# A change to a kernel

A Trainium2 kernel in raw Bass. Each change is traced through the code before it is run; then its result is given, and at the end why.

## The inputs

From the reference program:

~~~python
kernel_name = 'mk_prb_d1_jaxref_r4_a3a1dd'
~~~

The reference program's inputs, by name, type and shape:

~~~text
L0_attn_x: float32 [2, 2048, 256]
L0_attn_Wqk_t: float32 [256, 256]
L0_attn_Wv_t: float32 [256, 256]
L0_attn_Wo_t: float32 [256, 256]
L0_attn_tau_t: float32 [16, 1, 1]
L0_attn_Wqk_c: float32 [256, 256]
L0_attn_Wv_c: float32 [256, 256]
L0_attn_Wo_c: float32 [256, 256]
L0_attn_tau_c: float32 [8, 1, 1]
L0_attn_ln1_w: float32 [256]
L0_attn_ln1_b: float32 [256]
L0_attn_ln2_w: float32 [256]
L0_attn_ln2_b: float32 [256]
L0_attn_gamma1: float32 [256]
L0_attn_gamma2: float32 [256]
L0_ffn_router_W: float32 [256, 8]
L0_ffn_router_b: float32 [8]
L0_ffn_W1: float32 [8, 256, 1024]
L0_ffn_b1: float32 [8, 1024]
L0_ffn_W2: float32 [8, 1024, 256]
L0_ffn_b2: float32 [8, 256]
~~~

## The kernel

This version passes the check below. Parts that the changes do not touch are left out, as marked.

~~~python
from contextlib import ExitStack
import numpy as np
import concourse.bass as bass
from concourse import mybir
F32 = mybir.dt.float32
F32R = mybir.dt.float32r
I32 = mybir.dt.int32
U32 = mybir.dt.uint32
ALU = mybir.AluOpType
ACT = mybir.ActivationFunctionType
AX = mybir.AxisListType
P = 128
EPS = 1e-5
def at_least(eng, sem, value):
    if isinstance(value, int) and value <= 0:
        return
    eng.wait_ge(sem, value)
def apart(eng):
    eng.nop(nofuse=True)
def build(nc, x, Wqk_t, Wv_t, Wo_t, tau_t, Wqk_c, Wv_c, Wo_c, tau_c, ln1_w, ln1_b, ln2_w, ln2_b,
          gamma1, gamma2, router_W, router_b, W1, b1, W2, b2, out):
    NB, S, D = x.shape
    H = tau_t.shape[0]
    CH = tau_c.shape[0]
    DH = D // H
    CD = D // CH
    NE, _, F = W1.shape
    KC = D // P
    FC = F // P
    TOK = NB * S
    TILES = TOK // P
    TB = S // P
    GT = 4
    GROUPS = TILES // GT
    GN = GT * P
    GB = GROUPS // NB
    HC = P // DH
    SLOT_TILES = (TOK - NE) // P + NE
# ... lines 39 to 51 left out
    with ExitStack() as ctx:
        def sb(name, shape, dt=F32):
            return ctx.enter_context(nc.sbuf_tensor(name, shape, dt))
        def sem(name):
            return ctx.enter_context(nc.semaphore(name))
        ps = ctx.enter_context(nc.psum_tensor("ps", [P, 8, 512], F32))
        XNW = sb("XNW", [P, 3 * 2 * KC * F])
        XN = XNW[:, 0:TILES * D].rearrange("p (t d) -> p t d", t=TILES)
        XN_REST = XNW[:, TILES * D:]
        shared = sb("shared", [P, TILES * D])
        Vflat = sb("V", [P, NB * TB * D])
        V = Vflat[:, :].rearrange("p (b m h d) -> p b m h d", b=NB, m=TB, h=H)
        V_rows = Vflat[:, :].rearrange("p (b t n) -> p b t n", b=NB, t=TB)
        AT = Vflat[:, :].rearrange("p (b c n) -> p b c n", b=NB, c=KC)
        YG = shared[:, :].rearrange("p (t d) -> p t d", t=TILES)
        ident = sb("ident", [P, P])
        early = sb("early", [P, 3 * KC * D])
        wo = sb("wo", [P, KC, D])
        wqkc = sb("wqkc", [P, KC, D])
        woc = sb("woc", [P, KC, D])
# ... lines 72 to 79 stand in the diff
        tauc = sb("tauc", [P, KC])
        ones = sb("ones", [P, P])
        blockones = sb("blockones", [P, P])
        diag = sb("diag", [P, CD])
        gate = sb("gate", [P, TILES])
        pos_u = sb("pos_u", [P, TILES], U32)
        emap = sb("emap", [1, SLOT_TILES], I32)
        nhalf = sb("nhalf", [P, 2, GT])
        mv1 = sb("mv1", [P, 2, GT, 2])
        st1 = sb("st1", [P, 2, GT, 6])
        vv = sb("vv", [P, 2, 2, GT])
        ve1 = vv[:, :, 0]
        rs1 = sb("rs1", [P, 2, GT])
        rs_all = sb("rs_all", [P, 2, TILES])
        nmr = sb("nmr", [P, 2, GT])
# ... lines 95 to 102 left out
        def views(area):
            at = [0]
            def take(shape, dt=F32):
                n = int(np.prod(shape))
                words = n if dt == F32 else n // 2
                v = area[:, at[0]:at[0] + words]
                at[0] += words
                assert at[0] <= area.shape[1], at[0]
                if dt != F32:
                    v = v.bitcast(dt)
                if len(shape) > 1:
                    names = "abcdef"[:len(shape)]
                    v = v.rearrange("p (" + " ".join(names) + ") -> p " + " ".join(names),
                                    **{k: s for k, s in zip(names, shape)})
                return v
            return take
        DEEP = 4
        probs = views(shared[:, :])([DEEP, S])
        take = views(shared[:, :])
# ... lines 122 to 127 left out
        take = views(early[:, :])
# ... lines 129 to 131 left out
        take = views(early[:, :])
        xs = take([3, D])
        b2s = take([3, D])
        take = views(work[:, :])
# ... lines 136 to 175 left out
        late_loaded = sem("late_loaded")
# ... lines 177 to 226 left out
        HALF = P // 2
        AUX = 3 * DH
        ROWS = AUX + 4
# ... lines 230 to 233 left out
        def fill_stack(sp, i, hh):
            r0 = i * 2 * DH + hh * DH
            w = w_parts[:, bass.ds(i * 2 + hh, 1), :].rearrange("c h n -> (c h) n")
            for r in range(2):
                at = r * HALF
                for k, part in enumerate((0, 0, 1)):
                    sp.dma_start(stat_raw[at + k * DH:at + (k + 1) * DH, hh], q_parts[part, bass.ds(r0, DH), :]
                                 ).then_inc(stack_loaded[hh], 16)
                for k, part in enumerate((0, 1, 0)):
                    sp.dma_start(mov_raw[at + k * DH:at + (k + 1) * DH, hh].rearrange("d (k n) -> d k n", k=2),
                                 q_parts[part, bass.ds(r0, DH), :].rearrange("d (k r n) -> d r k n", r=2, k=2)[:, r]
                                 ).then_inc(stack_loaded[hh], 16)
                sp.dma_start(stat_raw[at + AUX + 2:at + AUX + 4, hh], w).then_inc(stack_loaded[hh], 16)
                sp.dma_start(mov_raw[at + AUX:at + AUX + 2, hh].rearrange("d (k n) -> d k n", k=2),
                             w.rearrange("d (k r n) -> d r k n", r=2, k=2)[:, r]).then_inc(stack_loaded[hh], 16)
        def fill_v(i, hh):
            head = 2 * i + hh
            nc.gpsimd.tensor_tensor(Vh[:, hh, :, 0:DH], V[:, bass.ds(head // H, 1), :, bass.ds(head % H, 1)]
                                    .rearrange("p b m h d -> p (b h m) d"),
# ... lines 253 to 259 stand in the diff
                def load_x(G, par):
                    at_least(sp, xn_ready, G - 1)
                    at_least(sp, z_ready, G - 1)
                    sp.dma_start(xg[:, par], xt[:, bass.ds(G * GT, GT), :]).then_inc(xload[par], 16)
                def keep(G, par):
                    sp.wait_ge(xn_ready, G + 1)
                    sp.dma_start(XN[:, bass.ds(G * GT, GT), :], xng[:, par]).then_inc(xn_kept[par], 16)
                    sp.dma_start(xn_rows[:, bass.ds(G * GT, GT), :], xng[:, par]).then_inc(xn_kept[par], 16)
                def store_q(G, par):
                    b, tok = G // GB, (G % GB) * GN
                    sp.wait_ge(q_split, G + 1)
                    for part in range(2):
                        sp.dma_start(q_parts[part, bass.ds(b * D, D), bass.ds(tok, GN)]
# ... lines 273 to 281 left out
                def const(dst, src):
                    sp.dma_start(dst, src).then_inc(const_loaded, 16)
# ... lines 284 to 324 left out
            def _(pool):
# ... lines 326 to 373 left out
                pool.wait_ge(v_taken, 2 * GB)
# ... lines 375 to 377 left out
            def _(dve):
                def stats_x(G, par):
# ... lines 380 to 393 left out
                    nc.vector.tensor_scalar(vv[:, par, 1], mv1[:, par, :, 1], 1.0 + EPS, EPS * EPS,
                                            ALU.mult, ALU.add).then_inc(var1_ready, 1)
# ... lines 396 to 406 left out
                def back(G, par):
                    dve.wait_ge(q_taken, 2 * G + 2)
                    at_least(dve, q_stored[par], 2 * 16 * (G // 2))
                    nc.vector.scalar_tensor_tensor(qr, qf, SPLIT, qf, ALU.mult, ALU.subtract).then_inc(rest_ready, 1)
# ... lines 411 to 414 left out
                    nc.vector.tensor_tensor(qp[:, par, 1], qf, qp[:, par, 0], ALU.subtract).then_inc(q_split, 1)
                def back_w(G, par):
                    rows = slice(0, 64)
# ... lines 418 to 426 left out
                    nc.vector.tensor_tensor(w[:, 1], wf[rows], w[:, 0], ALU.subtract).then_inc(w_split, 1)
# ... lines 428 to 438 left out
                nc.vector.tensor_scalar(tau_e[:, :], tau_e[:, :], 2.0 * QK_SCALE, None, ALU.mult).then_inc(scales_made, 1)
# ... lines 440 to 448 left out
                nc.vector.tensor_tensor(rinv, rinv, rs_all[:, 0], ALU.mult).then_inc(rinv_step, 1)
                dve.wait_ge(rinv_step, 2)
                dve.wait_ge(router_done, GROUPS)
                nc.vector.tensor_tensor(lg, ps[:, 2, 0:TILES * NE].rearrange("p (t e) -> p t e", e=NE),
                                        rinv.unsqueeze(2).broadcast_to([P, TILES, NE]), ALU.mult).then_inc(rinv_step, 1)
# ... lines 454 to 459 left out
            def _(act):
                def make_xn(G, par):
                    act.wait_ge(neg_mean_ready, G + 1)
                    at_least(act, xn_kept[par], 32 * (G // 2))
                    for t in range(GT):
                        last = nc.scalar.activation(xng[:, par, t], xg[:, par, t], ACT.Identity,
                                                    bias=nmr[:, par, t:t + 1],
                                                    scale=rs_all[:, 0, bass.ds(G * GT + t, 1)])
                    last.then_inc(xn_ready, 1)
                def take_turned(G, par, k):
# ... lines 470 to 472 left out
                    nc.scalar.copy(zT[:, par, k], ps[:, k]).then_inc(tr_taken, 1)
                def take_q(G, par):
                    for M in range(KC):
                        act.wait_ge(q_ready, 2 * G + M + 1)
# ... lines 477 to 487 left out
                def take_w(G, par):
                    act.wait_ge(w_ready, G + 1)
                    at_least(act, w_split, G)
                    nc.scalar.copy(wf[0:64], ps[0:64, 7]).then_inc(w_taken, 1)
# ... lines 492 to 514 left out
                nc.scalar.copy(bv[:, :], ps[:, 7, D:2 * D]).then_inc(weights_scaled, 1)
# ... lines 516 to 524 left out
                nc.scalar.copy(b1T, ps[:, 0, 0:NE * FC]).then_inc(b1_copied, 1)
                nc.scalar.copy(wvcT[:, :, :], ps[:, 1].rearrange("p (a b) -> p a b", a=KC))
            @block.tensor
            def _(pe):
                def turn(G, par, k):
                    if k == 0:
                        pe.wait_ge(z_ready, G + 1)
                    at_least(pe, tr_taken, 2 * (G - 1) + k + 1)
                    for t in range(GT):
                        last = nc.tensor.transpose(ps[:, k, t * P:(t + 1) * P],
                                                   zg[:, par, t, k * P:(k + 1) * P], ident[:, :])
                    last.then_inc(tr_ready, 1)
# ... lines 537 to 613 left out
        PAIRS = NB * H // 2
        STEPS = 2 * TB
        FIRST = PAIRS - SLOT_TILES // 3
# ... lines 617 to 634 left out
        y_stored = [sem(f"y_stored{k}") for k in range(3)]
# ... lines 636 to 638 left out
        def expert_plan():
            rounds = [[] for _ in range(ROUNDS)]
            for tt in range(3):
                at = 5 * tt
# ... lines 643 to 655 left out
        def bank(k):
# ... lines 657 to 667 left out
        def store_y(i, tt):
            n = 3 * (i - FIRST) + tt
            nc.gpsimd.wait_ge(y_taken, n + 1)
            nc.gpsimd.dma_start(y_slots[bass.ds(n * P, P), :], ysb[:, tt]).then_inc(y_stored[tt], 16)
        def load_xn(tt):
            nc.sync.wait_ge(y_taken, 3 * (PAIRS - 1 - FIRST) + tt + 1)
            for G in HOMES[tt]:
                at = slice(G * GT, (G + 1) * GT)
                nc.sync.dma_start(XN[:, at], xn_rows[:, at]).then_inc(xn_back[tt], 16)
# ... lines 677 to 681 left out
        def norm_o(i, hh):
# ... lines 683 to 687 left out
            nc.vector.tensor_tensor(o[:, :, 0:DH], o[:, :, 0:DH], rec.unsqueeze(2).broadcast_to([P, TB, DH]),
                                    ALU.mult).then_inc(o_scaled, 1)
# ... lines 690 to 692 left out
        with nc.Block() as block:
            @block.sync
            def _(sp):
# ... lines 696 to 698 left out
                def load_tile(i, tt):
                    n = 3 * (i - FIRST) + tt
                    at_least(sp, y_taken, n - 2)
                    e = sp.value_load(emap[0:1, bass.ds(n, 1)], min_val=0, max_val=NE - 1)
                    def get(dst, src):
                        sp.dma_start(dst, src).then_inc(tile_loaded[tt], 16)
                    get(xs[:, tt], x_slots[bass.ds(n * P, P), :])
                    get(w1s[:, tt], W1[bass.ds(e, 1)].rearrange("e (c p) f -> p (e c) f", p=P))
                    get(b1s[:, tt], b1_cols[bass.ds(e, 1)].rearrange("e p c -> (e p) c"))
                    get(w2s[:, tt], W2[bass.ds(e, 1)].rearrange("e (c p) n -> p (e c) n", p=P))
                    get(b2s[:, tt], b2[bass.ds(e, 1), :].broadcast_to([P, D]))
                sp.wait_ge(zero_made, 1)
                sp.dma_start(x_slots.rearrange("(k p) d -> p k d", p=P),
# ... lines 712 to 719 stand in the diff
                                 tau_c.rearrange("h a b -> h (a b)")[h:h + 1, :].broadcast_to([CD, 1])
                                 ).then_inc(late_loaded, 16)
                for par in range(2):
                    sp.wait_ge(q_stored[par], 2 * 16 * GROUPS // 2)
                    sp.wait_ge(w_stored[par], 2 * 16 * GROUPS // 2)
                for i in range(FIRST - 1):
# ... lines 726 to 729 left out
                sp.wait_ge(scattered, 16 * TILES)
                for tt in range(3):
                    load_tile(FIRST, tt)
# ... lines 733 to 750 left out
            def _(pool):
# ... lines 752 to 759 left out
                for t in range(TILES):
# ... lines 761 to 763 left out
                    nc.gpsimd.indirect_dma_start(x_slots, bass.IndirectOffsetOnAxis(ap=pos_u[:, t:t + 1], axis=0),
                                                 XN[:, t], None).then_inc(scattered, 16)
# ... lines 766 to 807 left out
            def _(dve):
# ... lines 809 to 815 left out
                def expert_body(i):
                    rounds = expert_plan()
                    use = use_numbers(rounds)
                    for n in range(ROUNDS):
# ... lines 820 to 823 left out
                        for u in rounds[n]:
                            kind, a, b = u
                            if kind == "y":
                                if b == FC - 1:
                                    dve.wait_ge(y_ready, 3 * (i - FIRST) + a + 1)
# ... lines 829 to 831 left out
                            else:
                                k = use[u]
                                dve.wait_ge(ring_ready, ring_base(i) + k + 1)
                                if kind == "x":
                                    nc.vector.tensor_copy(xsT[:, a, b], ps[:, bank(k), 0:P]).then_inc(ring_taken, 1)
                                else:
                                    nc.vector.tensor_scalar(hT[:, b], ps[:, bank(k), 0:P], b1s[:, a, b:b + 1], 0.0,
                                                            ALU.add, ALU.max).then_inc(ring_taken, 1)
# ... lines 840 to 844 left out
                def mark(ins):
                    n[0] += 1
                    ins.then_inc(dve_route_step, 1)
                    dve.wait_ge(dve_route_step, n[0])
# ... lines 849 to 855 left out
                nc.vector.tensor_tensor(lg, lg, over_experts(mx), ALU.subtract).then_inc(logits_shifted, 1)
# ... lines 857 to 880 left out
                mark(nc.vector.tensor_scalar(s8[:, 5], s8[:, 4], float(P), None, ALU.mult))
                mark(nc.vector.tensor_tensor(cum, cum, cnt, ALU.subtract))
                mark(nc.vector.tensor_tensor(cum, cum, over_tiles(s8[:, 5]), ALU.add))
                mark(nc.vector.tensor_tensor(cum, ps[:, Y, 0:TILES * NE].rearrange("p (t e) -> p t e", e=NE), cum, ALU.add))
                mark(nc.vector.tensor_tensor(cum, cum, mask, ALU.mult))
                mark(nc.vector.tensor_reduce(mx, cum, AX.X, ALU.add))
                ends = s8[0:1, 3].unsqueeze(1).broadcast_to([1, SLOT_TILES, NE])
                mark(nc.vector.tensor_tensor(ek[0:1], io_k[0:1].unsqueeze(2).broadcast_to([1, SLOT_TILES, NE]), ends,
                                             ALU.is_ge))
                mark(nc.vector.tensor_reduce(ek1[0:1], ek[0:1], AX.X, ALU.add))
                mark(nc.vector.tensor_scalar(ek1[0:1], ek1[0:1], float(NE - 1), None, ALU.min))
                mark(nc.vector.tensor_copy(emap[:, :], ek1[0:1]))
                nc.vector.tensor_copy(pos_u[:, :], mx).then_inc(routed, 1)
# ... lines 894 to 899 stand in the diff
                with dve.Fori(1, FIRST) as i:
                    plain_body(i)
                expert_body(FIRST)
                with dve.Fori(FIRST + 1, PAIRS) as i:
                    expert_body(i)
            @block.tensor
            def _(pe):
                def logits(i, s):
# ... lines 908 to 911 left out
                    for half in range(2):
                        at_least(pe, probs_ready, 2 * g + half - 1)
                        for r in range(2):
                            rows = slice(r * HALF, r * HALF + ROWS)
# ... lines 916 to 944 left out
                def expert(i, u, use):
# ... lines 946 to 957 left out
                    if kind == "x":
                        if b == 0:
                            pe.wait_ge(tile_loaded[a], 16 * TILE_DMAS * (i - FIRST + 1))
                        nc.tensor.transpose(ps[:, bank(k), 0:P], xs[:, a, b * P:(b + 1) * P],
                                            ident[:, :]).then_inc(ring_ready, 1)
# ... lines 963 to 983 left out
                pe.wait_ge(o_cleared, 1)
                plain_body(0, route=True)
                with pe.Fori(1, FIRST) as i:
                    plain_body(i)
                expert_body(FIRST)
                with pe.Fori(FIRST + 1, PAIRS - 1) as i:
# ... lines 990 to 1026 stand in the diff
        gram_done = sem("gram_done")
        gram_copied = sem("gram_copied")
# ... lines 1029 to 1034 stand in the diff
        alg_step = sem("alg_step")
        blocks_cleared = sem("blocks_cleared")
        alg_shifted = sem("alg_shifted")
        alg_exp = sem("alg_exp")
        p_ready = sem("p_ready")
        r_ready = sem("r_ready")
# ... lines 1041 to 1047 stand in the diff
        with nc.Block() as block:
            @block.sync
            def _(sp):
                def load(G, par):
                    sp.wait_ge(x_added, G - 1)
                    sp.dma_start(xg[:, par], xt[:, bass.ds(G * GT, GT), :]).then_inc(x_again[par], 16)
                def store(G):
                    sp.wait_ge(fin_taken, 2 * G + 2)
                    sp.dma_start(outt[:, bass.ds(G * GT, GT), :], XN[:, bass.ds(G * GT, GT)]).then_inc(out_stored, 16)
                load_xn(2)
                sp.wait_ge(o_stored, 16 * NCHUNK * NB * H)
                sp.wait_ge(v_copied, NB * H)
                for j in range(NCHUNK):
                    at = slice(j * 512, (j + 1) * 512)
                    sp.dma_start(AT[:, 1, :, at], a_turned[D:2 * D, at].rearrange("(c p) n -> p c n", p=P)
                                 ).then_inc(at_loaded[1], 16)
                with sp.Fori(1, GROUPS // 2) as it:
                    for par in range(2):
                        load(2 * it + par, par)
                with sp.Fori(0, GROUPS) as G:
                    store(G)
                sp.wait_ge(out_stored, 16 * GROUPS)
            @block.gpsimd
# ... lines 1071 to 1079 stand in the diff
                for tt in (1, 2):
                    store_y(PAIRS - 1, tt)
                store_o(PAIRS - 1, 1)
                for G in range(GROUPS):
                    rstd(G, G % 2)
                    if G == 0:
                        for tt in range(3):
                            pool.wait_ge(y_stored[tt], 16 * (PAIRS - FIRST))
                    if G > 1:
                        add_x(G - 2, G % 2)
# ... lines 1090 to 1110 stand in the diff
                def exp_of(b):
                    act.wait_ge(alg_shifted, b + 1)
                    nc.scalar.activation(ll[:, b], ll[:, b], ACT.Exp).then_inc(alg_exp, 1)
# ... lines 1114 to 1169 stand in the diff
                    for t in range(GT):
                        last = nc.vector.bn_stats(st1[:, par, t], tile(XN, G, t))
                    last.then_inc(stats3_step, 1)
                    dve.wait_ge(stats3_step, 2 * G + 1)
                    for t in range(GT):
                        last = nc.vector.bn_aggr(mv1[:, par, t], st1[:, par, t])
# ... lines 1176 to 1195 stand in the diff
                    ins.then_inc(alg_step, 1)
# ... lines 1197 to 1202 stand in the diff
                    for r in range(P // CD):
                        q = slice(r * CD, (r + 1) * CD)
                        last = nc.vector.tensor_copy(dd[q, b], dots[q, :, q])
                    mark(last)
                    nc.vector.tensor_tensor(dm[:, b], dd[:, b], diag[:, :].unsqueeze(1).broadcast_to([P, KC, CD]),
                                            ALU.mult).then_inc(own_ready, 1)
                    dve.wait_ge(own_ready, b + 1)
                    mark(nc.vector.tensor_reduce(c4[:, b, 0], dm[:, b], AX.X, ALU.add))
                def shifted_logits(b):
                    l = ll[:, b]
                    dve.wait_ge(norms_ready, b + 1)
                    mark(nc.vector.scalar_tensor_tensor(
# ... lines 1215 to 1219 left out
                    nc.vector.tensor_tensor(l, l, wide(c4[:, b, 1]), ALU.subtract).then_inc(alg_shifted, 1)
                def probabilities(b):
                    l = ll[:, b]
                    dve.wait_ge(alg_exp, b + 1)
                    mark(nc.vector.tensor_reduce(c4[:, b, 2], l, AX.X, ALU.add))
                    mark(nc.vector.reciprocal(c4[:, b, 2], c4[:, b, 2]))
                    for r in range(P // CD):
                        q = slice(r * CD, (r + 1) * CD)
                        last = nc.vector.tensor_tensor(pblk[q, b, :, q], l[q],
                                                       c4[q, b, 2].unsqueeze(2).broadcast_to([CD, KC, CD]), ALU.mult)
                    last.then_inc(p_ready, 1)
                def fold(b):
                    dve.wait_ge(m_ready, b + 1)
# ... lines 1233 to 1275 stand in the diff
                        at_least(pe, x1_ready, 2 * (G - 1) + k + 1)
                        for t in range(2):
                            cols = slice(at + (2 * k + t) * P, at + (2 * k + t + 1) * P)
                            for c in range(KC):
# ... lines 1280 to 1320 stand in the diff
                    nc.tensor.matmul(ps[:, D_BANK[b], KC * P:KC * (P + CD)], blockones[:, :],
# ... lines 1322 to 1328 stand in the diff
                    last.then_inc(r_ready, 1)
                def product_m(b):
                    pe.wait_ge(r_copied, b + 1)
                    for k in range(KC):
                        for d in range(KC):
# ... lines 1334 to 1391 stand in the diff
        "ln2_b": "L0_attn_ln2_b", "gamma1": "L0_attn_gamma1", "gamma2": "L0_attn_gamma2",
        "router_W": "L0_ffn_router_W", "router_b": "L0_ffn_router_b", "W1": "L0_ffn_W1", "b1": "L0_ffn_b1",
        "W2": "L0_ffn_W2", "b2": "L0_ffn_b2"}
def kernel(**inputs):
    import numpy as _np
    import concourse.bacc as _bacc
# ... lines 1398 to 1409 left out
~~~

## The check

Each version is built for the chip and then run in the instruction-level simulator with its race detector on. The run must end, and the outputs must be finite and agree with the reference within bounds. A version can fail by a data race, a semaphore race, a deadlock, NaN or inf, wrong values, a read of memory that it has not written, or a refusal by the build. The simulator fills memory that was never written with NaN and refuses most reads of bytes that still belong to an earlier tile. The race detector takes semaphore waits and drains, with what follows from them, as order. Queue order serves between TensorE's matmuls and transposes, except in the row-tile case below; on another engine it does not order a compute instruction's write after an earlier compute instruction's read, whatever the distance. It also counts as data races, when nothing orders them, two engines on one PSUM bank and 32-partition quadrant, reads included; two matmuls from different row tiles of one tiling mode into one bank and quadrant; and two Pool instructions in which different Q7 cores both read or both write the same 16 partitions, the cores being counted from each operand's start partition. A wait on an engine's compute instruction covers its earlier compute instructions. Most reads of SBUF or PSUM bytes last written under another tensor's name are refused, padding included.

## Change 1, to the kernel above

~~~diff
--- before.py
+++ after.py
@@ -72,8 +72,9 @@
         wvcT = sb("wvcT", [P, KC, D])
         l1w = sb("l1w", [P, KC])
         l1b = sb("l1b", [P, KC])
-        l2w = sb("l2w", [P, D])
-        l2b = sb("l2b", [P, D])
+        wqks = sb("wqks", [P, KC, D])
+        l2w = sb("l2w", [P, KC])
+        l2b = sb("l2b", [P, KC])
         g1r = sb("g1r", [P, D])
         g2r = sb("g2r", [P, D])
         tau_e = sb("tau_e", [P, NB * H])
@@ -253,7 +254,7 @@
                                     bv_heads[:, bass.ds(head % H, 1)].broadcast_to([P, TB, DH]), ALU.add
                                     ).then_inc(v_copied, 1)
         N_CONST = 8 + NB
-        N_LATE = 7 + CH
+        N_LATE = 5 + 2 * KC + CH
         with nc.Block() as block:
             @block.sync
             def _(sp):
@@ -712,8 +713,12 @@
                              zero.unsqueeze(1).broadcast_to([P, SLOT_TILES, D])).then_inc(slots_zeroed, 16)
                 for dst, src in ((wo, Wo_t), (wqkc, Wqk_c), (woc, Wo_c)):
                     sp.dma_start(dst[:, :, :], src.rearrange("(c p) n -> p c n", p=P)).then_inc(late_loaded, 16)
-                for dst, src in ((l2w, ln2_w), (l2b, ln2_b), (g1r, gamma1), (g2r, gamma2)):
+                for dst, src in ((g1r, gamma1), (g2r, gamma2)):
                     sp.dma_start(dst[:, :], src.partition_broadcast(P)).then_inc(late_loaded, 16)
+                for c in range(KC):
+                    for dst, src in ((l2w, ln2_w), (l2b, ln2_b)):
+                        sp.dma_start(dst[:, c:c + 1], src[c * P:(c + 1) * P].rearrange("(p a) -> p a", a=1)
+                                     ).then_inc(late_loaded, 16)
                 for h in range(CH):
                     c, r = h // 4, h % 4
                     sp.dma_start(tauc[r * CD:(r + 1) * CD, c:c + 1],
@@ -894,6 +899,8 @@
                 dve.wait_ge(late_loaded, 16 * N_LATE)
                 mark(nc.vector.tensor_tensor(wo[:, :, :], wo[:, :, :],
                                              g1r[:, :].unsqueeze(1).broadcast_to([P, KC, D]), ALU.mult))
+                for c in range(KC):
+                    mark(nc.vector.tensor_scalar(wqks[:, c], wqkc[:, c], l2w[:, c:c + 1], None, ALU.mult))
                 mark(nc.vector.tensor_scalar(tauc[:, :], tauc[:, :], CQ_SCALE, None, ALU.mult))
                 mark(nc.vector.tensor_reduce(diag[:, :], ident[:, :].rearrange("p (a b) -> p b a", b=CD), AX.X, ALU.add))
                 plain_body(0)
@@ -990,37 +997,42 @@
                     expert_body(i)
                 expert_body(PAIRS - 1, True)
         mid.close()
-        late = sb("late", [P, 15616])
-        take = views(late[:, :])
-        a2T = [take([TOK])]
-        a2g = take([2, GT, D])
-        pblk = take([NB, KC, P])
-        dd = take([NB, KC, CD])
-        dm = take([NB, KC, CD])
-        ll = take([NB, KC, CD])
-        c4 = take([NB, 3, KC])
-        take([1900])
-        a2T.append(take([TOK]))
-        a2s = take([2, KC, GN])
+        late = sb("late", [P, 16000])
+        def place(at, shape):
+            n = int(np.prod(shape))
+            return views(late[:, at:at + n])(shape)
+        a2T = [place(0, [TOK]), place(8752, [TOK])]
+        z2g = place(4096, [2, GT, D + 1])
+        pblk = place(6152, [NB, KC, P])
+        dd = place(7712, [NB, KC, CD])
+        dm = place(7840, [NB, KC, CD])
+        ll = place(7968, [NB, KC, CD])
+        c4 = place(8096, [NB, 3, KC])
+        gcorner = place(8112, [NB, P])
+        srow = place(12848, [NB, D])
+        bqrow = place(13360, [D])
+        trow = place(14400, [NB, D])
         take_m = views(XN_REST)
-        gram = take_m([NB, KC, D])
+        gz = take_m([NB, 2 * D - P + 2])
         t1 = take_m([NB, KC, D])
         rr = take_m([NB, KC, D])
         mb = take_m([NB, KC, D])
+        S0, G1, S1 = D, D + 1, D + 1 + P
         T_BANK, D_BANK, R_BANK, M_BANK = (6, 5), (7, 7), (4, 4), (6, 5)
         FIN = (2, 0)
-        def use_a2(G):
-            return 2 * G
-        gathered = sem("gathered")
+        gathered = [sem(f"gathered{G}") for G in range(GROUPS)]
         ring3_ready = sem("ring3_ready")
         ring3_taken = sem("ring3_taken")
         wo_ready = sem("wo_ready")
         x1_ready = sem("x1_ready")
         stats3_step = sem("stats3_step")
-        a2_step = sem("a2_step")
         var3_ready = sem("var3_ready")
         rstd3_ready = sem("rstd3_ready")
-        a2_ready = sem("a2_ready")
+        neg_mean3_ready = sem("neg_mean3_ready")
+        z2_ready = sem("z2_ready")
+        ones_set = sem("ones_set")
+        bq_ready = sem("bq_ready")
+        bq_copied = sem("bq_copied")
         expert_added = sem("expert_added")
         x_added = sem("x_added")
         gram_cleared = sem("gram_cleared")
@@ -1029,6 +1041,8 @@
         corner_turned = sem("corner_turned")
         t_ready = sem("t_ready")
         t_copied = sem("t_copied")
+        tlast_ready = sem("tlast_ready")
+        trow_ready = sem("trow_ready")
         dots_ready = sem("dots_ready")
         own_ready = sem("own_ready")
         norms_ready = sem("norms_ready")
@@ -1041,7 +1055,6 @@
         r_copied = sem("r_copied")
         m_ready = sem("m_ready")
         mb_ready = sem("mb_ready")
-        staged = sem("staged")
         fin_ready = sem("fin_ready")
         fin_taken = sem("fin_taken")
         out_stored = sem("out_stored")
@@ -1071,9 +1084,10 @@
             def _(pool):
                 def rstd(G, par):
                     pool.wait_ge(var3_ready, G + 1)
+                    at_least(pool, z2_ready, G - 1)
                     nc.gpsimd.tensor_tensor(rs1[:, par], ve1[:, par], nhalf[:, 0], ALU.pow).then_inc(rstd3_ready, 1)
                 def add_x(G, par):
-                    pool.wait_ge(a2_ready, G + 1)
+                    pool.wait_ge(z2_ready, G + 1)
                     pool.wait_ge(x_again[par], 16 * (G // 2) + 16)
                     xv = XN[:, G * GT:(G + 1) * GT]
                     nc.gpsimd.tensor_tensor(xv, xv, xg[:, par], ALU.add).then_inc(x_added, 1)
@@ -1090,21 +1104,30 @@
                     for t in range(G * GT, (G + 1) * GT):
                         nc.gpsimd.indirect_dma_start(YG[:, t], None, y_slots,
                                                      bass.IndirectOffsetOnAxis(ap=pos_u[:, t:t + 1], axis=0)
-                                                     ).then_inc(gathered, 16)
+                                                     ).then_inc(gathered[G], 16)
                 add_x(GROUPS - 2, 0)
                 add_x(GROUPS - 1, 1)
             @block.scalar
             def _(act):
-                def take_a2(G, par):
+                def make_z2(G, par):
+                    act.wait_ge(neg_mean3_ready, G + 1)
+                    if G >= 2:
+                        act.wait_ge(ring3_ready, 2 * (G - 2) + KC)
+                    for t in range(GT):
+                        last = nc.scalar.activation(z2g[:, par, t, 0:D], XN[:, G * GT + t], ACT.Identity,
+                                                    bias=nmr[:, par, t:t + 1], scale=rs1[:, par, t:t + 1])
+                    last.then_inc(z2_ready, 1)
+                def take_a2(G):
                     for c in range(KC):
-                        act.wait_ge(ring3_ready, use_a2(G) + c + 1)
-                        nc.scalar.copy(a2T[c][:, G * GN:(G + 1) * GN], ps[:, c]).then_inc(ring3_taken, 1)
+                        act.wait_ge(ring3_ready, 2 * G + c + 1)
+                        nc.scalar.activation(a2T[c][:, G * GN:(G + 1) * GN], ps[:, c], ACT.Identity,
+                                             bias=l2b[:, c:c + 1], scale=l2w[:, c:c + 1]).then_inc(ring3_taken, 1)
                 def take_gram(b):
                     act.wait_ge(gram_done, GB * (b + 1))
-                    bank = ps[:, 4 + b].rearrange("p (c n) -> p c n", c=KC)
-                    nc.scalar.copy(gram[:, b], bank).then_inc(gram_copied, 1)
+                    nc.scalar.copy(gz[:, b], ps[:, 4 + b, 0:2 * D - P + 2]).then_inc(gram_copied, 1)
                     act.wait_ge(corner_turned, b + 1)
-                    nc.scalar.copy(gram[:, b, 1, 0:P], bank[:, 1, 0:P]).then_inc(gram_copied, 1)
+                    nc.scalar.copy(gcorner[:, b], ps[:, T_BANK[b], 0:P])
+                    nc.scalar.copy(srow[0:1, b], ps[0:1, T_BANK[b], P:P + D]).then_inc(gram_copied, 1)
                 def take_t(b):
                     act.wait_ge(t_ready, b + 1)
                     nc.scalar.copy(t1[:, b].rearrange("p c n -> p (c n)"), ps[:, T_BANK[b]]).then_inc(t_copied, 1)
@@ -1114,56 +1137,53 @@
                 def take_r(b):
                     act.wait_ge(r_ready, b + 1)
                     nc.scalar.copy(rr[:, b].rearrange("p c n -> p (c n)"), ps[:, R_BANK[b]]).then_inc(r_copied, 1)
-                def stage_f(G, par):
-                    at_least(act, fin_ready, 2 * (G - 1))
-                    nc.scalar.copy(a2s[:, par, 0], a2T[0][:, bass.ds(G * GN, GN)])
-                    nc.scalar.copy(a2s[:, par, 1], a2T[1][:, bass.ds(G * GN, GN)]).then_inc(staged, 1)
-                for G in range(GB):
-                    take_a2(G, G % 2)
+                act.wait_ge(bq_ready, 1)
+                nc.scalar.copy(bqrow[0:1], ps[0:1, D_BANK[0], 0:D]).then_inc(bq_copied, 1)
+                make_z2(0, 0)
+                make_z2(1, 1)
+                for G in range(GB - 1):
+                    take_a2(G)
+                    make_z2(G + 2, G % 2)
+                take_a2(GB - 1)
                 take_gram(0)
                 take_t(0)
-                for tt in range(3):
-                    act.wait_ge(y_stored[tt], 16 * (PAIRS - FIRST))
-                take_a2(GROUPS - 4, 0)
-                take_a2(GROUPS - 3, 1)
+                make_z2(GROUPS - 3, 1)
+                take_a2(GROUPS - 4)
+                make_z2(GROUPS - 2, 0)
+                take_a2(GROUPS - 3)
                 exp_of(0)
-                stage_f(0, 0)
-                stage_f(1, 1)
-                take_a2(GROUPS - 2, 0)
+                make_z2(GROUPS - 1, 1)
+                take_a2(GROUPS - 2)
                 take_r(0)
-                take_a2(GROUPS - 1, 1)
+                take_a2(GROUPS - 1)
                 take_gram(1)
                 take_t(1)
-                stage_f(2, 0)
                 exp_of(1)
-                stage_f(3, 1)
                 take_r(1)
-                with act.Fori(GB // 2, GROUPS // 2) as it:
-                    for par in range(2):
-                        stage_f(2 * it + par, par)
             @block.vector
             def _(dve):
                 turn_o(PAIRS - 1, 1)
                 dve.wait_ge(o_turned, NB * H)
                 nc.vector.memset(ps[:, 4:6], 0.0).then_inc(gram_cleared, 1)
+                nc.vector.memset(z2g[:, :, :, D:D + 1], 1.0).then_inc(ones_set, 1)
                 norm_o(PAIRS - 1, 1)
                 def tile(v, G, t):
-                    return v[:, bass.ds(G * GT + t, 1)].rearrange("p a d -> p (a d)")
-                def add_expert(G, par):
+                    return v[:, G * GT + t]
+                def add_expert(G):
                     dve.wait_ge(x_added, G + 1)
+                    dve.wait_ge(gathered[G], 16 * GT)
                     for t in range(GT):
                         last = nc.vector.scalar_tensor_tensor(tile(XN, G, t), tile(YG, G, t),
-                                                              gate[:, bass.ds(G * GT + t, 1)], tile(XN, G, t),
+                                                              gate[:, G * GT + t:G * GT + t + 1], tile(XN, G, t),
                                                               ALU.mult, ALU.add)
                     last.then_inc(expert_added, 1)
-                    dve.wait_ge(expert_added, G + 1)
                 def make_x1(G, par):
                     for tt in range(3):
                         if G in HOMES[tt]:
                             dve.wait_ge(xn_back[tt], 16 * len(HOMES[tt]))
                     for k in range(2):
                         dve.wait_ge(wo_ready, 2 * G + k + 1)
-                        xv = XN[:, bass.ds(G * GT + 2 * k, 2)]
+                        xv = XN[:, G * GT + 2 * k:G * GT + 2 * k + 2]
                         nc.vector.tensor_tensor(xv, ps[:, 2 + k].rearrange("p (t d) -> p t d", t=2), xv,
                                                 ALU.add).then_inc(x1_ready, 1)
                     dve.wait_ge(x1_ready, 2 * G + 2)
@@ -1176,20 +1196,11 @@
                     last.then_inc(stats3_step, 1)
                     dve.wait_ge(stats3_step, 2 * G + 2)
                     nc.vector.tensor_scalar(ve1[:, par], mv1[:, par, :, 1], EPS, None, ALU.add).then_inc(var3_ready, 1)
-                def make_a2(G, par):
-                    at_least(dve, gram_done, G - 1)
-                    if G >= 2:
-                        dve.wait_ge(ring3_ready, use_a2(G - 2) + KC)
-                    for t in range(GT):
-                        last = nc.vector.scalar_tensor_tensor(a2g[:, par, t], tile(XN, G, t), mv1[:, par, t, 0:1],
-                                                              l2w[:, :], ALU.subtract, ALU.mult)
-                    last.then_inc(a2_step, 1)
+                def make_nmr(G, par):
                     dve.wait_ge(rstd3_ready, G + 1)
-                    dve.wait_ge(a2_step, G + 1)
-                    for t in range(GT):
-                        last = nc.vector.scalar_tensor_tensor(a2g[:, par, t], a2g[:, par, t], rs1[:, par, t:t + 1],
-                                                              l2b[:, :], ALU.mult, ALU.add)
-                    last.then_inc(a2_ready, 1)
+                    at_least(dve, z2_ready, G - 1)
+                    nc.vector.scalar_tensor_tensor(nmr[:, par], mv1[:, par, :, 0], -1.0, rs1[:, par], ALU.mult, ALU.mult
+                                                   ).then_inc(neg_mean3_ready, 1)
                 n = [0]
                 def mark(ins):
                     n[0] += 1
@@ -1197,6 +1208,11 @@
                     dve.wait_ge(alg_step, n[0])
                 def wide(v):
                     return v.unsqueeze(2).broadcast_to([P, KC, CD])
+                def last_row(b):
+                    dve.wait_ge(tlast_ready, b + 1)
+                    dve.wait_ge(bq_copied, 1)
+                    nc.vector.scalar_tensor_tensor(trow[0:1, b], bqrow[0:1], float(S), ps[0:1, R_BANK[b], 0:D],
+                                                   ALU.mult, ALU.add).then_inc(trow_ready, 1)
                 def own_dots(b):
                     dots = ps[:, D_BANK[b], 0:KC * P].rearrange("p (k c) -> p k c", k=KC)
                     dve.wait_ge(dots_ready, b + 1)
@@ -1233,43 +1249,56 @@
                     nc.vector.tensor_tensor(mb[:, b], ps[:, M_BANK[b]].rearrange("p (c n) -> p c n", c=KC),
                                             g2r[:, :].unsqueeze(1).broadcast_to([P, KC, D]), ALU.mult
                                             ).then_inc(mb_ready, 1)
-                def final(G, par):
-                    add_expert(G, par)
+                def final(G):
+                    dve.wait_ge(expert_added, G + 1)
                     for k in range(2):
                         dve.wait_ge(fin_ready, 2 * G + k + 1)
-                        xv = XN[:, bass.ds(G * GT + 2 * k, 2)]
-                        nc.vector.tensor_tensor(xv, ps[:, FIN[par] + k].rearrange("p (t d) -> p t d", t=2), xv,
+                        xv = XN[:, G * GT + 2 * k:G * GT + 2 * k + 2]
+                        nc.vector.tensor_tensor(xv, ps[:, FIN[G % 2] + k].rearrange("p (t d) -> p t d", t=2), xv,
                                                 ALU.add).then_inc(fin_taken, 1)
-                make_x1(0, 0)
+                def x1(G):
+                    make_x1(G, G % 2)
+                    make_nmr(G, G % 2)
+                x1(0)
                 nc.vector.memset(pblk, 0.0).then_inc(blocks_cleared, 1)
-                for G in range(GB + 1):
-                    make_x1(G + 1, (G + 1) % 2)
-                    make_a2(G, G % 2)
-                make_x1(GROUPS - 2, 0)
-                make_a2(GROUPS - 3, 1)
+                for G in range(1, GB + 1):
+                    x1(G)
+                add_expert(0)
+                x1(GROUPS - 3)
+                add_expert(1)
+                x1(GROUPS - 2)
+                last_row(0)
+                add_expert(2)
                 own_dots(0)
-                make_a2(GROUPS - 2, 0)
+                x1(GROUPS - 1)
                 shifted_logits(0)
-                make_x1(GROUPS - 1, 1)
+                add_expert(3)
                 dve.wait_ge(blocks_cleared, 1)
                 probabilities(0)
-                make_a2(GROUPS - 1, 1)
                 fold(0)
-                dve.wait_ge(gathered, 16 * TILES)
-                final(0, 0)
+                last_row(1)
+                final(0)
                 own_dots(1)
-                final(1, 1)
+                add_expert(4)
+                final(1)
                 shifted_logits(1)
+                add_expert(5)
                 probabilities(1)
-                final(2, 0)
+                final(2)
                 fold(1)
-                final(3, 1)
-                with dve.Fori(GB // 2, GROUPS // 2) as it:
-                    for par in range(2):
-                        final(2 * it + par, par)
+                add_expert(6)
+                final(3)
+                add_expert(7)
+                for G in range(GB, GROUPS):
+                    final(G)
             @block.tensor
             def _(pe):
-                def project(G, par):
+                def shift_row():
+                    for c in range(KC):
+                        last = nc.tensor.matmul(ps[0:1, D_BANK[0], 0:D], l2b[:, c:c + 1], wqkc[:, c],
+                                                start=(c == 0), stop=(c == KC - 1))
+                    last.then_inc(bq_ready, 1)
+                def project(G):
                     b, at = G // GB, (G % GB) * GN
                     pe.wait_ge(at_loaded[b], 16 if b == 0 else 16 * NCHUNK)
                     for k in range(2):
@@ -1280,41 +1309,56 @@
                                 last = nc.tensor.matmul(ps[:, 2 + k, t * D:(t + 1) * D], AT[:, b, c, cols], wo[:, c],
                                                         start=(c == 0), stop=(c == KC - 1))
                         last.then_inc(wo_ready, 1)
-                def turn_a2(G, par):
-                    pe.wait_ge(a2_ready, G + 1)
+                def turn_a2(G):
                     for c in range(KC):
-                        at_least(pe, ring3_taken, use_a2(G) + c - 1)
+                        at_least(pe, ring3_taken, 2 * G + c - 1)
                         for t in range(GT):
-                            last = nc.tensor.transpose(ps[:, c, t * P:(t + 1) * P], a2g[:, par, t, c * P:(c + 1) * P],
-                                                       ident[:, :])
+                            last = nc.tensor.transpose(ps[:, c, t * P:(t + 1) * P],
+                                                       z2g[:, G % 2, t, c * P:(c + 1) * P], ident[:, :])
                         last.then_inc(ring3_ready, 1)
-                def gram_of(G, par):
-                    pe.wait_ge(a2_ready, G + 1)
+                def gram_of(G):
+                    pe.wait_ge(z2_ready, G + 1)
                     bank = ps[:, 4 + G // GB]
                     for t in range(GT):
-                        nc.tensor.matmul(bank[:, 0:D], a2g[:, par, t, 0:P], a2g[:, par, t],
-                                         start=False, stop=False, skip_group_check=True)
-                        last = nc.tensor.matmul(bank[:, D + P:2 * D], a2g[:, par, t, P:D], a2g[:, par, t, P:D],
+                        z = z2g[:, G % 2, t]
+                        nc.tensor.matmul(bank[:, 0:G1], z[:, 0:P], z, start=False, stop=False, skip_group_check=True)
+                        last = nc.tensor.matmul(bank[:, G1:S1 + 1], z[:, P:D], z[:, P:D + 1],
                                                 start=False, stop=False, skip_group_check=True)
                     last.then_inc(gram_done, 1)
                 def corner(b):
                     pe.wait_ge(gram_copied, 2 * b + 1)
-                    nc.tensor.transpose(ps[:, 4 + b, D:D + P], gram[:, b, 0, P:D], ident[:, :]).then_inc(corner_turned, 1)
+                    nc.tensor.transpose(ps[:, T_BANK[b], 0:P], gz[:, b, P:D], ident[:, :])
+                    for c, at in enumerate((S0, S1)):
+                        last = nc.tensor.matmul(ps[0:1, T_BANK[b], (c + 1) * P:(c + 2) * P], gz[:, b, at:at + 1],
+                                                ident[:, :], start=True, stop=True)
+                    last.then_inc(corner_turned, 1)
                 def product_t(b):
+                    pe.wait_ge(bq_copied, 1)
                     pe.wait_ge(gram_copied, 2 * b + 2)
+                    rows = ((gz[:, b, 0:P], gcorner[:, b]), (gz[:, b, P:D], gz[:, b, G1:S1]))
                     for M in range(KC):
                         for c in range(KC):
-                            last = nc.tensor.matmul(ps[:, T_BANK[b], M * D:(M + 1) * D], gram[:, b, c, M * P:(M + 1) * P],
-                                                    wqkc[:, c], start=(c == 0), stop=(c == KC - 1))
+                            nc.tensor.matmul(ps[:, T_BANK[b], M * D:(M + 1) * D], rows[M][c], wqks[:, c],
+                                             start=(c == 0), stop=False)
+                        last = nc.tensor.matmul(ps[:, T_BANK[b], M * D:(M + 1) * D], srow[0:1, b, M * P:(M + 1) * P],
+                                                bqrow[0:1], start=False, stop=True)
                     last.then_inc(t_ready, 1)
+                    at_least(pe, r_copied, b)
+                    for c, at in enumerate((S0, S1)):
+                        last = nc.tensor.matmul(ps[0:1, R_BANK[b], 0:D], gz[:, b, at:at + 1], wqks[:, c],
+                                                start=(c == 0), stop=(c == KC - 1))
+                    last.then_inc(tlast_ready, 1)
                 def product_dots(b):
                     pe.wait_ge(t_copied, b + 1)
+                    pe.wait_ge(trow_ready, b + 1)
                     at_least(pe, alg_shifted, b)
                     for M in range(KC):
+                        cols = slice(M * P, (M + 1) * P)
                         for c in range(KC):
-                            last = nc.tensor.matmul(ps[:, D_BANK[b], M * P:(M + 1) * P],
-                                                    wqkc[:, c, M * P:(M + 1) * P], t1[:, b, c, M * P:(M + 1) * P],
-                                                    start=(c == 0), stop=(c == KC - 1))
+                            nc.tensor.matmul(ps[:, D_BANK[b], cols], wqks[:, c, cols], t1[:, b, c, cols],
+                                             start=(c == 0), stop=False)
+                        last = nc.tensor.matmul(ps[:, D_BANK[b], cols], bqrow[0:1, cols], trow[0:1, b, cols],
+                                                start=False, stop=True)
                     last.then_inc(dots_ready, 1)
                 def product_norms(b):
                     pe.wait_ge(own_ready, b + 1)
@@ -1322,7 +1366,7 @@
                                      dm[:, b].rearrange("p k c -> p (k c)"), start=True, stop=True).then_inc(norms_ready, 1)
                 def product_r(b):
                     pe.wait_ge(p_ready, b + 1)
-                    at_least(pe, r_copied, b)
+                    pe.wait_ge(trow_ready, b + 1)
                     for c in range(KC):
                         last = nc.tensor.matmul(ps[:, R_BANK[b], c * D:(c + 1) * D], pblk[:, b, c], woc[:, c],
                                                 start=True, stop=True)
@@ -1334,58 +1378,53 @@
                             last = nc.tensor.matmul(ps[:, M_BANK[b], k * D:(k + 1) * D], wvcT[:, d, k * P:(k + 1) * P],
                                                     rr[:, b, d], start=(d == 0), stop=(d == KC - 1))
                     last.then_inc(m_ready, 1)
-                def finals(G, par):
-                    b = G // GB
-                    pe.wait_ge(staged, G + 1)
+                def finals(G):
+                    pe.wait_ge(mb_ready, G // GB + 1)
                     for k in range(2):
                         at_least(pe, fin_taken, 2 * (G - 2) + k + 1)
                         for t in range(2):
+                            cols = slice(G * GN + (2 * k + t) * P, G * GN + (2 * k + t + 1) * P)
                             for c in range(KC):
-                                last = nc.tensor.matmul(ps[:, FIN[par] + k, t * D:(t + 1) * D],
-                                                        a2s[:, par, c, (2 * k + t) * P:(2 * k + t + 1) * P],
-                                                        mb[:, bass.ds(b, 1), c].rearrange("p a n -> p (a n)"),
-                                                        start=(c == 0), stop=(c == KC - 1))
+                                last = nc.tensor.matmul(ps[:, FIN[G % 2] + k, t * D:(t + 1) * D], a2T[c][:, cols],
+                                                        mb[:, G // GB, c], start=(c == 0), stop=(c == KC - 1))
                         last.then_inc(fin_ready, 1)
-                def turn(G, par):
-                    gram_of(G, par)
-                    turn_a2(G, par)
-                    project(G + 3, 1 - par)
+                shift_row()
+                for G in range(3):
+                    project(G)
                 pe.wait_ge(gram_cleared, 1)
-                for G in range(3):
-                    project(G, G % 2)
+                pe.wait_ge(ones_set, 1)
                 for G in range(GB):
-                    turn(G, G % 2)
+                    gram_of(G)
+                    turn_a2(G)
+                    project(G + 3)
                 corner(0)
                 product_t(0)
-                gram_of(GROUPS - 4, 0)
+                gram_of(GROUPS - 4)
                 product_dots(0)
-                turn_a2(GROUPS - 4, 0)
-                project(GROUPS - 1, 1)
-                gram_of(GROUPS - 3, 1)
-                turn_a2(GROUPS - 3, 1)
+                turn_a2(GROUPS - 4)
+                project(GROUPS - 1)
+                gram_of(GROUPS - 3)
+                turn_a2(GROUPS - 3)
                 product_norms(0)
-                gram_of(GROUPS - 2, 0)
-                turn_a2(GROUPS - 2, 0)
+                gram_of(GROUPS - 2)
+                turn_a2(GROUPS - 2)
                 product_r(0)
                 product_m(0)
-                gram_of(GROUPS - 1, 1)
-                turn_a2(GROUPS - 1, 1)
+                gram_of(GROUPS - 1)
+                turn_a2(GROUPS - 1)
                 corner(1)
                 product_t(1)
                 pe.wait_ge(ring3_taken, 2 * GROUPS)
-                pe.wait_ge(mb_ready, 1)
-                finals(0, 0)
+                finals(0)
                 product_dots(1)
-                finals(1, 1)
+                finals(1)
                 product_norms(1)
-                finals(2, 0)
+                finals(2)
                 product_r(1)
-                finals(3, 1)
+                finals(3)
                 product_m(1)
-                pe.wait_ge(mb_ready, 2)
-                with pe.Fori(GB // 2, GROUPS // 2) as it:
-                    for par in range(2):
-                        finals(2 * it + par, par)
+                for G in range(GB, GROUPS):
+                    finals(G)
 _INS = {"x": "L0_attn_x", "Wqk_t": "L0_attn_Wqk_t", "Wv_t": "L0_attn_Wv_t", "Wo_t": "L0_attn_Wo_t",
         "tau_t": "L0_attn_tau_t", "Wqk_c": "L0_attn_Wqk_c", "Wv_c": "L0_attn_Wv_c", "Wo_c": "L0_attn_Wo_c",
         "tau_c": "L0_attn_tau_c", "ln1_w": "L0_attn_ln1_w", "ln1_b": "L0_attn_ln1_b", "ln2_w": "L0_attn_ln2_w",
~~~

### Trace

1. Hunks in order.
   - `wqks` is added, and `l2w`/`l2b` shrink to [P, KC].
   - `N_LATE` becomes 5+2*KC+CH, and the loads become columns.
   - DVE fills `wqks`.
   - `late` grows from 15616 to 16000 words with explicit places. `gz` replaces `gram`. Semaphores change, and `gathered` is now one per group.
   - Pool `rstd`/`add_x` wait on `z2_ready`.
   - ACT gets `make_z2`, a scaled `take_a2`, `gcorner`, `srow` and `bqrow`. It loses staging and its `y_stored` waits.
   - DVE gets the ones column, `make_nmr`, `last_row` and earlier `add_expert` calls.
   - PE gets `shift_row`, 257-column gram matmuls, K=1 terms and a row in bank 4. Its first projects precede the `gram_cleared` wait.

2. Load count. The DMAs are 3 weights, 2 gammas, 2*KC columns and CH taus, which is 5+2*KC+CH. `dve.wait_ge(late_loaded, 16 * N_LATE)` precedes the `wqks` writes, each inside `mark`. The count agrees.

3. Sizes. The code gives D=256 and KC=2 (two 128-column halves, a bank holding KC*D=512). The schedule gives GROUPS=8, GB=4, TILES=32 and CD=32.
   - Places: a2T0 0–4096, z2g 4096–6152 (2·4·257=2056), pblk –6664, dd 7712–7840, dm –7968, ll –8096, c4 –8108, gcorner 8112–8368.
   - Then a2T1 8752–12848, srow –13360, bqrow –13616, trow 14400–14912. None overlap, and all fit in 16000.
   - `gz` takes 2·386=772 words where `gram` took 1024, so XN_REST shrinks in use.
   - Outer tensors grow by 512−508=4 words and `late` by 384, about 1.5 KiB. The SBUF total cannot be formed because allocations are left out.

4. Gram layout. `bank[:, 0:G1]` is columns 0–256, with the sum in 256 (S0). `bank[:, G1:S1 + 1]` is 257–385, with the sum in 385 (S1). The copy takes 0:386, and both outputs stay in one bank. The bank is memset to 0 and uses no start flag, which the Trainium skill's PSUM page allows on trn2: adding to zero and overwriting agree. PE waits for `gram_cleared` and `ones_set` before the first gram.

5. Algebra. With a2 = z·w+b, Q = zW' + 1·bq. T = GzW' + s·bq, and trow = sᵀW' + S·bq. The dots are W'ᵀT + bqᵀtrow. For M=0, `rows` takes Gz00 and the turned corner. For M=1 it takes Gz01 and Gz11. The lhsT orientation matches. `srow` comes from S0 at columns P:2P and S1 at 2P:3P. The values agree with the old formula.

6. Can the K=1 matmuls break accumulation? Each follows the two c terms of its own region with start=False and the same bank. The other region's start=True clears bits only before it begins or after it is complete. All K=1 operands start at partition 0, so no two different row tiles of one mode meet.

7. PSUM banks.
   - Bank 7: `shift_row` is read before `bq_copied`, which `product_t` waits for ahead of the dots.
   - Bank 6: the corner(0) output is read before `gram_copied` 2. T(0) is read before `t_copied`. M(0) comes later.
   - Bank 5: corner(1) waits for `gram_copied` 3, and T(1) for 4.
   - Bank 4: the tlast(0) row follows the copy of gram(0). product_r waits for `trow_ready`. tlast(1) waits for `r_copied` 1. Each handover has a semaphore.

8. Projects before `gram_cleared` write banks 2 and 3, while DVE may still run `turn_o(PAIRS-1, 1)`. Does `turn_o` read those banks, or bank 7? Its body is left out. DVE waits for `o_turned` right before `memset(ps[:, 4:6])`, which points to its source lying within banks 4 and 5. No printed line shows a conflict.

9. z2g reuse. make_z2(2) waits for ring3_ready 2, the last of turn_a2(0), after gram_of(0) in PE order. make_z2(7) waits for 12, turn_a2(5). The rs1 rewrite waits for z2_ready G-1, which covers ACT, and also DVE's nmr because make_z2 waited for it. The nmr rewrite has the same wait. The mv1 rewrite by bn_aggr(2) follows a DVE wait on `stats3_step` 5, raised by an instruction later than nmr(0). That closes the same-engine write after read.

10. Removed ACT `y_stored` waits. Pool waits on `y_stored` after rstd(0), hence before rstd(1). That leads to nmr(1) and then make_z2(1,1), which ACT runs before any take_a2. So a2T writes stay behind the stores. `bqrow` and the z2g ones are earlier. They would collide only if live mid tensors lay at 13360–13616 or 4096–6152. The old a2g already stood over nearly all of the second range. The first sits before an unused hole 13616–14400, which could hold a 768-word `ysb`. The mid layout is left out.

11. Is norm_o harmed by the ones memset placed before it? The old code kept 7052–8952 free of early writes, and z2g lies outside that. New dd/gcorner inside it are written only after project(4) has waited for `at_loaded[1]`, hence after `o_stored`. a2T1 reaches 8752–8952 earlier, at take_a2(0), and no printed line names an owner there.

12. Deadlock walk.
    - x1(4) needs rstd(4), z2_ready 3, turn_a2(0): fine. x1(6) needs project(6) after turn_a2(3) and z2_ready 5.
    - last_row(0) needs tlast(0), which follows take_gram(0), itself after take_a2(3); product_dots(0) then gets trow. x1(7) needs project(7) after turn_a2(4), with ring3_taken 8 met by take_a2(3).
    - exp_of(0) follows take_a2(5). PE has run gram and turn 5 and norms(0) by then.
    - fold(0), last_row(1) and final(0) meet PE's product_m(0), product_t(1) and finals(0).
    - add_expert(7) needs add_x(7) and load(7), whose wait is x_added 6. finals(4) needs mb_ready 2, raised by fold(1), before final(4). No cycle appears.

13. Tail data. add_x waits for z2_ready, so ACT and DVE have finished reading XN. add_expert waits for x_added and gathered[G]=64, exactly its four DMAs. final waits for expert_added, and store waits for fin_taken.

14. Operands. Trow takes one PSUM input, ACT's bias and scale are [P,1], Pool never touches PSUM, and PE writes at most 257 columns. Each new name is written before it is read.

15. Nothing printed fails. The riskiest new access is the early `bqrow` write over the freed mid area, with the `y_stored` waits gone from ACT. The wait inside Pool's G==0 branch closes this for a2T, while `bqrow` rests on placement. A pass is forecast, with residual risk in hidden placement and space.

Verdict before the run: it passes the check (chance of passing: 73 in 100).

### Result

The version passed the check. It also gave the right result on a Trainium2 chip.

## Why change 1 passed

A near version failed with a data race:

~~~text
RaceCondition: Single-core race (core 0)
WRITE(rs1) without proper synchronization with prior op READ(rs1) which is Activation instruction #1141, but this WRITE is only synchronized with Activation instructions through #1139.
Prior Instruction I-6240 : ACT Activation wait:S[neg_mean3_ready]>=1 out=[dt.float32@late_set+4096:[[16000, 128], [1, 256]]] in=[dt.float32@XNW_set:[[12288, 128], [1, 256]], dt.float32@nmr_set:[[8, 128], [1, 1]], dt.float32@rs1_set:[[8, 128], [1, 1]], 0] func=ActivationFunctionType.Identity 
[cut]
~~~

From that version to this one:

~~~diff
--- before.py
+++ after.py
@@ -1085,4 +1085,5 @@
                 def rstd(G, par):
                     pool.wait_ge(var3_ready, G + 1)
+                    at_least(pool, z2_ready, G - 1)
                     nc.gpsimd.tensor_tensor(rs1[:, par], ve1[:, par], nhalf[:, 0], ALU.pow).then_inc(rstd3_ready, 1)
                 def add_x(G, par):
~~~

`rs1` has two parity slots. `rstd(2, 0)` on Pool rewrites the slot that `make_z2(0, 0)` on ACT reads as `scale=rs1[:, par, t:t + 1]`. The line that orders them is `at_least(pool, z2_ready, G - 1)`: at G=2 Pool waits for `z2_ready` 1, raised by the last activation of `make_z2(0, 0)`.

Without it, Pool's wait at G=2 is `var3_ready` 3. DVE raises that after `make_nmr(1, 1)`, whose own `at_least(dve, z2_ready, G - 1)` has value 0 and emits nothing. The DVE wait for `z2_ready` 1 stands in `make_nmr(2, 0)`, after `rstd3_ready` 3, so it comes after the rewrite. `add_x(0, 0)`, which waits for `z2_ready` 1, also follows `rstd(2, 0)`.

The message fits: the prior op I-6240 waits `S[neg_mean3_ready]>=1` and writes `late` at 4096 with 256 columns, which is `z2g` slot 0, tile 0, and it reads `nmr` and `rs1`. The write to `rs1` was synchronized only through Activation #1139, short of #1141. The message does not print the writer; `rstd(2, 0)` is likely, as the added line stands directly before that write.

The deciding rule is the check's: semaphore waits and drains, with what follows from them, count as order.

The trace in hindsight. The forecast was right. Step 9 decided it: "The rs1 rewrite waits for z2_ready G-1, which covers ACT", and it also closes DVE's read through ACT's wait on `neg_mean3_ready`. Step 15 ranked the `bqrow` placement as riskier, while the near version shows the `rs1` wait was the one needed.



Steps 8, 10 and 11 rested on left-out lines: the banks of `turn_o`, the mid layout and the owner of 8752–8952. Step 3 left the total space open. The pass settles these for the checker: the build had room, and no race or stale read was found there. The chip run gave the right result once and does not by itself prove each ordering.

To carry over. When a two-slot per-partition scalar gains a reader on another engine, check that the producer's rewrite of group G waits for that reader's group G-2. A matching wait on a third engine that itself depends on the rewrite comes too late.
